# A change to a kernel

A Trainium2 kernel in raw Bass. Each change is traced through the code before it is run; then its result is given, and at the end why.

## The inputs

From the reference program:

~~~python
kernel_name = 'mk_lm_tower_d1_tok_ids768_r4_78cf5c'
~~~

The reference program's inputs, by name, type and shape:

~~~text
x: int32 [8, 512]
L0_tok_quantum_params: float32 [8000, 3, 6, 2]
L0_tok_post_w: float32 [192, 6]
L0_tok_post_b: float32 [192]
L0_attn_W_qkv: float32 [192, 576]
L0_attn_b_qkv: float32 [576]
L0_ffn_Wg: float32 [192, 8]
L0_ffn_W1: float32 [8, 192, 384]
L0_ffn_b1: float32 [8, 384]
L0_ffn_W2: float32 [8, 384, 192]
L0_ffn_b2: float32 [8, 192]
~~~

## The kernel

This version passes the check below. Parts that the changes do not touch are left out, as marked.

~~~python
import itertools
import math
from contextlib import ExitStack
import numpy as np
import concourse.bass as bass
from concourse import mybir
ALU = mybir.AluOpType
ACT = mybir.ActivationFunctionType
AX = mybir.AxisListType
F32 = mybir.dt.float32
I32 = mybir.dt.int32
U32 = mybir.dt.uint32
BF16 = mybir.dt.bfloat16
QUBITS = 6
LAYERS = 3
ANGLES = LAYERS * QUBITS * 2
EPS = 1e-5
ROUNDER = 1.5 * 2.0 ** 23
TWO_PI_HIGH = 6.28125
TWO_PI_LOW = 2 * math.pi - TWO_PI_HIGH
PI_BELOW = 3.1415925
CHUNK_BATCHES = (4, 4)
def build(nc, token_ids, angles, emb_two, emb_raw, qkv_w, gate_w, up_w, down_w, out):
    P = 128
    TOKENS = token_ids.shape[0] * token_ids.shape[1]
    BATCHES, SEQ = token_ids.shape
    D = qkv_w.shape[1] // 3
    D1 = D - P
    K1 = D1 + 1
    TILES = SEQ // P
    T = TOKENS // P
    E = gate_w.shape[1]
    HID = up_w.shape[1] // E
    HC = HID // P
    SCALE = 1.0 / math.sqrt(D)
    REGION = TOKENS + P
    STEP = 4
    BLOCKS = 2 * TOKENS // P + E - 1
    STEPS = -(-BLOCKS // STEP)
    ROWS = E * REGION + 2 * STEP * P
    RING = 4
    RESULTS = 8
    CHUNKS = len(CHUNK_BATCHES)
    LAST = [sum(CHUNK_BATCHES[:c + 1]) for c in range(CHUNKS)]
    TILE0 = [(LAST[c] - CHUNK_BATCHES[c]) * TILES for c in range(CHUNKS)]
    COUNT = [n * TILES for n in CHUNK_BATCHES]
    CT = max(COUNT)
    LATE = [LAST[c] - 2 for c in range(CHUNKS - 1)]
    USED = ANGLES - QUBITS
    F = P // TILES
    PU = QUBITS + 1
    UNIT = 2 * QUBITS + 3
    GATE = UNIT + 1
    SHARE, DEST = UNIT + 1, UNIT + 2
    SHIFT = QUBITS + 2
    routed = nc.dram_tensor("routed", (ROWS, F), F32, kind="Internal").ap()
    ids_view = token_ids.rearrange("b (p j) -> p b j", j=TILES)
    out_rows = out.rearrange("b s d -> (b s) d")
    out_view = out.rearrange("b (p j) d -> b p (j d)", j=TILES)
    ctx = ExitStack()
    with ctx:
        def sb(name, shape, dt=F32):
            return ctx.enter_context(nc.sbuf_tensor(name, shape, dt))
        def sem(name):
            return ctx.enter_context(nc.semaphore(name))
        ids = sb("ids", [P, BATCHES, TILES], I32)
        theta_all = sb("theta_all", [P, T, ANGLES])
        angle_stages = sb("angle_stages", [P, 3, CT, ANGLES])
        turns, turned, folded = [angle_stages[:, i] for i in range(3)]
        sine = sb("sine", [P, 2, USED, CT])
        cosine = sb("cosine", [P, 2, USED, CT])
        half_pi = sb("half_pi", [P, 1])
        def table(name, *dims):
            return sb(name, [P, int(np.prod(dims)) * CT]), dims
        bloch = table("bloch", QUBITS, 8)
        turn = table("turn", QUBITS, 3)
        turn_s = table("turn_s", QUBITS)
        step_m = table("step_m", QUBITS - 2, 8)
        chain = table("chain", QUBITS, 16)
        chain_q = table("chain_q", 4, 2, 2, 2)
        ends = table("ends", 6)
        tails = table("tails", 6)
        parity = table("parity", QUBITS - 1, 2)
        pair_b = table("pair_b", QUBITS - 2, 2, 3)
        pair_e = table("pair_e", QUBITS - 1, 9)
        pair_s = table("pair_s", QUBITS - 1, 2)
        pair_d = table("pair_d", QUBITS - 1, 3)
        first_h = table("first_h", 4)
        first_w = table("first_w", 2)
        last_r = table("last_r", 9)
        last_t = table("last_t", 8)
        last_v = table("last_v", 2)
        last_2 = table("last_2", 6)
        last_a = table("last_a", 3, 4)
        last_c = table("last_c", 2, 8)
        z_exp = table("z_exp", QUBITS)
        z_tmp = table("z_tmp", 2, QUBITS - 1)
        x_exp = table("x_exp", QUBITS)
        ev = sb("ev", [P, T, F])
        u = sb("u", [P, T, F])
        ident = sb("ident", [P, P])
        ones = sb("ones", [P, P])
        before_f = sb("before_f", [P, P])
        before = sb("before", [P, P], BF16)
        ones_b = sb("ones_b", [P, P], BF16)
        minus_half = sb("minus_half", [P, CT])
        blk_i = sb("blk_i", [P, BLOCKS], I32)
        blk = sb("blk", [P, BLOCKS])
        exp_i = sb("exp_i", [P, E], I32)
        exp_f = sb("exp_f", [P, E])
        pad_rows = sb("pad_rows", [P, REGION // P, F])
        gelu_ahead = sb("gelu_ahead", [P, 1])
        lift = sb("lift", [P, 2, D + 1])
        raw = sb("raw", [P, D + 2])
        wqkv0 = sb("wqkv0", [P, 3 * D])
        wqkv1 = sb("wqkv1", [K1, 3 * D])
        wg0 = sb("wg0", [P, E])
        wg1 = sb("wg1", [D1, E])
        up0 = sb("up0", [P, E, HID])
        up1 = sb("up1", [P, E, HID])
        lift_sum = sb("lift_sum", [P, 2])
        lift_mean = sb("lift_mean", [P, 2])
        lt0 = sb("lt0", [P, 2, P])
        lt1 = sb("lt1", [K1, 2, P])
        lqk0 = sb("lqk0", [P, 2, P])
        lqk1 = sb("lqk1", [D1, 2, P])
        m2 = sb("m2", [P, D])
        m2_sum = sb("m2_sum", [P, 1])
        m2_mean = sb("m2_mean", [P, 1])
        m2c = sb("m2c", [P, D + 1])
        mt0 = sb("mt0", [P, P])
        mt1 = sb("mt1", [K1, P])
        own_i = sb("own_i", [P, 1], I32)
        own = sb("own", [P, 1])
        feature = sb("feature", [P, F])
        spread0 = sb("spread0", [P, E, P])
        spread1 = sb("spread1", [K1, E, P])
        var2_w = sb("var2_w", [P, TILES, GATE + E])
        form_d = sb("form_d", [F, 2, E, E])
        form_w = sb("form_w", [P, 2, E, E])
        form_p = sb("form_p", [P, CT, 2, E, PU])
        form_s = sb("form_s", [P, CT, 2, E])
        up_all = sb("up_all", [P, HID])
        up_room = [up0[:, :, :].rearrange("p e h -> p (e h)"), 0]
        up_room_1 = [up1[:, :, :].rearrange("p e h -> p (e h)"), 0]
        angle_room = [angle_stages[:, :, :, :].rearrange("p a t f -> p (a t f)"), 0]
        def behind(room, pattern, **sizes):
            size = int(np.prod(list(sizes.values())))
            room[1] += size
            return room[0][:, room[1] - size:room[1]].rearrange(pattern, **sizes)
        down = sb("down", [P, E * HC * D])
        u_rep = sb("u_rep", [P, 2, TILES, TILES, F])
        w_rep = sb("w_rep", [P, 2, TILES, TILES, F])
        ge = behind(angle_room, "p (e m) -> p e m", e=E, m=BLOCKS)
        ge_w = behind(angle_room, "p (h e m) -> p h e m", h=2, e=E - 1, m=BLOCKS)
        var1_p = sb("var1_p", [P, CT, PU])
        var1_s = sb("var1_s", [P, CT])
        ve1 = sb("ve1", [P, CT])
        rs1 = sb("rs1", [P, CT])
        w = sb("w", [P, T, F])
        nmax = sb("nmax", [P, 2, TILES])
        wt = sb("wt", [P, 2, P])
        keys_t = sb("keys_t", [P, 3, SEQ])
        queries_t = sb("queries_t", [P, SEQ])
        prob = sb("prob", [P, TILES, SEQ])
        context_t = sb("context_t", [P, P])
        rinv = sb("rinv", [P, TILES])
        at = sb("at", [P, P])
        t2 = sb("t2", [P, TILES, GATE + E])
        var2_p = sb("var2_p", [P, TILES, GATE])
        var2_s = sb("var2_s", [P, TILES])
        ve2 = sb("ve2", [P, TILES])
        rs2 = sb("rs2", [P, TILES])
        top = sb("top", [P, TILES, E])
        top_i = sb("top_i", [P, TILES, E], U32)
        gap = sb("gap", [P, TILES])
        gap_2 = sb("gap_2", [P, TILES])
        gap_e = sb("gap_e", [P, TILES])
        gap_1 = sb("gap_1", [P, TILES])
        choice = sb("choice", [P, 2, 2, TILES])
        mask = sb("mask", [P, 2, 2, TILES, E])
        both = sb("both", [P, BATCHES + 1, TILES + 1, E], BF16)
        shared = sb("shared", [P, 2, TILES, E])
        slot_e = sb("slot_e", [P, 2, TILES, E])
        slot_r = sb("slot_r", [P, 2, TILES])
        slot = sb("slot", [P, BATCHES, 2, TILES], I32)
        rows = sb("rows", [P, BATCHES, 2, TILES, F])
        a2t = sb("a2t", [P, P])
        hres = sb("hres", [P, BATCHES, TILES * D])
        count_i = sb("count_i", [P, 3, E], I32)
        nblk_i = sb("nblk_i", [P, 3, E], I32)
        nblk = sb("nblk", [P, 3, E])
        seen = sb("seen", [P, 2, E])
        shared_last = sb("shared_last", [P, 3, E - 1])
        first_late = sb("first_late", [P, E - 1])
        cum = sb("cum", [P, 2, E])
        skip = sb("skip", [P, E])
        t_exp = sb("t_exp", [P, BLOCKS])
        t_skip = sb("t_skip", [P, BLOCKS])
        t_first = sb("t_first", [P, BLOCKS])
        t_i = sb("t_i", [P, 3, BLOCKS], I32)
        xb = behind(up_room_1, "p (r n f) -> p r n f", r=RING, n=STEP, f=F)
        y = behind(up_room_1, "p (n d) -> p n d", n=RESULTS, d=D)
        t_own = behind(up_room_1, "p (m x) -> p m x", m=BLOCKS, x=1)
        pick = behind(up_room, "p (r n f) -> p r n f", r=2, n=STEP, f=F)
        up_now = behind(up_room, "p (r h) -> p r h", r=2, h=HID)
        xt = behind(up_room, "p (x t) -> p x t", x=1, t=P)
        hid = behind(up_room, "p (n h) -> p n h", n=STEP, h=HID)
        bank_a = ctx.enter_context(nc.psum_tensor("bank_a", [P, TILES, 512], F32))
        bank_b = ctx.enter_context(nc.psum_tensor("bank_b", [P, 2, 512], F32))
        bank_c = ctx.enter_context(nc.psum_tensor("bank_c", [P, 512], F32))
        bank_d = ctx.enter_context(nc.psum_tensor("bank_d", [P, 512], F32))
        ids_in = sem("ids_in")
        angles_in = [sem(f"angles_in{c}") for c in range(CHUNKS)]
        small_in = sem("small_in")
        up_in = sem("up_in")
        down_in = sem("down_in")
        pads_ready = sem("pads_ready")
        pads_out = sem("pads_out")
        const_done = sem("const_done")
        dve_step = sem("dve_step")
        circuit_step = sem("circuit_step")
        ring_ready = sem("ring_ready")
        pair_step = sem("pair_step")
        pairs_done = sem("pairs_done")
        ident_done = sem("ident_done")
        ones_done = sem("ones_done")
        rows_clear = sem("rows_clear")
        reduced = sem("reduced")
        folded_done = sem("folded_done")
        trig_done = sem("trig_done")
        pool_step = sem("pool_step")
        centered = sem("centered")
        lift_done = sem("lift_done")
        lift_copied = sem("lift_copied")
        lifted_done = sem("lifted_done")
        lifted_copied = sem("lifted_copied")
        u_spread = sem("u_spread")
        w_spread = sem("w_spread")
        score_done = sem("score_done")
        score_spread = sem("score_spread")
        score_rep = sem("score_rep")
        weights_done = sem("weights_done")
        m2_centered = sem("m2_centered")
        m2t_done = sem("m2t_done")
        m2t_copied = sem("m2t_copied")
        gram_done = sem("gram_done")
        up_done = sem("up_done")
        up_copied = sem("up_copied")
        ev_done = sem("ev_done")
        var1_done = sem("var1_done")
        rs1_done = sem("rs1_done")
        u_done = sem("u_done")
        w_done = sem("w_done")
        keys_done = sem("keys_done")
        keys_copied = sem("keys_copied")
        wt_done = sem("wt_done")
        wt_copied = sem("wt_copied")
        s_done = sem("s_done")
        max_done = sem("max_done")
        w_rep_done = sem("w_rep_done")
        queries_done = sem("queries_done")
        queries_copied = sem("queries_copied")
        st_done = sem("st_done")
        exp_done = sem("exp_done")
        context_done = sem("context_done")
        context_copied = sem("context_copied")
        pv_done = sem("pv_done")
        pu_done = sem("pu_done")
        at_done = sem("at_done")
        at_copied = sem("at_copied")
        t2_done = sem("t2_done")
        t2_copied = sem("t2_copied")
        var2_done = sem("var2_done")
        rs2_done = sem("rs2_done")
        mask_done = sem("mask_done")
        rank_done = sem("rank_done")
        rank_read = sem("rank_read")
        gap_done = sem("gap_done")
        gap_exp = sem("gap_exp")
        gates_done = sem("gates_done")
        a2t_done = sem("a2t_done")
        a2t_copied = sem("a2t_copied")
        h2_done = sem("h2_done")
        h2_copied = sem("h2_copied")
        slot_done = sem("slot_done")
        scattered = sem("scattered")
        h2_out = sem("h2_out")
        count_done = sem("count_done")
        table_done = sem("table_done")
        order_done = sem("order_done")
        block_in = [sem(f"block_in{r}") for r in range(RING)]
        pick_done = sem("pick_done")
        picked = sem("picked")
        up_now_copied = sem("up_now_copied")
        xt_done = sem("xt_done")
        xt_copied = sem("xt_copied")
        hid_done = sem("hid_done")
        gelu_done = sem("gelu_done")
        y_mm = sem("y_mm")
        y_done = sem("y_done")
        added = [sem(f"added{n}") for n in range(RESULTS)]
        landed = sem("landed")
        passed = sem("passed")
        def blocks_of(s):
            return range(s * STEP, min(s * STEP + STEP, BLOCKS))
        def of(entry, n):
            tensor, dims = entry
            names = "abcd"[0:len(dims)]
            return tensor[:, 0:int(np.prod(dims)) * n].rearrange(
                f"p ({' '.join(names)} t) -> p {' '.join(names)} t", **dict(zip(names, dims)))
        def angle(table, c, layer, gate):
            first = (2 * layer + gate) * QUBITS
            return table[:, c % 2, first:first + QUBITS, 0:COUNT[c]]
        def sin_of(c, layer, gate):
            return angle(sine, c, layer, gate)
        def cos_of(c, layer, gate):
            return angle(cosine, c, layer, gate)
        def hold(eng):
            eng.sem_inc(passed, 1)
        block = ctx.enter_context(nc.Block())
        @block.sync
        def _(sp):
            sp.dma_start(ids[:, :, :], ids_view).then_inc(ids_in, 16)
            sp.dma_start(lift[:, :, :], emb_two).then_inc(small_in, 16)
            sp.dma_start(wqkv0[:, :], qkv_w[0:P, :]).then_inc(small_in, 16)
            sp.dma_start(wqkv1[:, :], qkv_w[P:D + 1, :]).then_inc(small_in, 16)
            sp.dma_start(raw[:, :], emb_raw).then_inc(small_in, 16)
            sp.dma_start(wg0[:, :], gate_w[0:P, :]).then_inc(small_in, 16)
            sp.dma_start(wg1[:, :], gate_w[P:D, :]).then_inc(small_in, 16)
            sp.dma_start(up0[:, :, :], up_w[0:P, :].rearrange("p (e h) -> p e h", e=E)).then_inc(up_in, 16)
            sp.dma_start(up1[0:K1, :, :], up_w[P:D + 1, :].rearrange("p (e h) -> p e h", e=E)).then_inc(up_in, 16)
            sp.wait_ge(ev_done, 1)
            sp.wait_ge(pads_ready, 2)
            for e in range(E):
                sp.dma_start(routed[e * REGION:(e + 1) * REGION, :].rearrange("(p n) f -> p n f", p=P),
                             pad_rows[:, :, :]).then_inc(pads_out, 16)
            sp.dma_start(routed[E * REGION:ROWS, :].rearrange("(p n) f -> p n f", p=P),
                         pad_rows[:, 0:2 * STEP, :]).then_inc(pads_out, 16)
            sp.dma_start(down[:, :], down_w).then_inc(down_in, 16)
            for b in range(BATCHES):
                sp.wait_ge(h2_copied, 2 * b + 2)
                sp.dma_start(out_view[b], hres[:, b, :]).then_inc(h2_out, 16)
            def load_block(m):
                row = sp.value_load(t_i[0:1, 0, m:m + 1], min_val=0, max_val=ROWS - P)
                sp.dma_start(xb[:, m // STEP % RING, m % STEP, :], routed[bass.ds(row, P), :]
                             ).then_inc(block_in[m // STEP % RING], 16)
            sp.sem_inc(landed, 1)
            sp.wait_ge(scattered, 16 * 2 * T)
            sp.wait_ge(table_done, 1)
            for m in range(RING * STEP):
                if m >= STEP or m % 2 == 0:
                    load_block(m)
            for m in range(BLOCKS):
                sp.wait_ge(added[m % RESULTS], 16 * (m // RESULTS) + 16)
                sp.sem_inc(landed, 1)
                if m + RING * STEP < BLOCKS:
                    load_block(m + RING * STEP)
            sp.wait_ge(h2_out, 16 * BATCHES)
        @block.gpsimd
        def _(pool):
            steps = [0]
            def step(instruction):
                steps[0] += 1
                instruction.then_inc(pool_step, 1)
            def join():
                pool.wait_ge(pool_step, steps[0])
            step(pool.memset(ident[:, :], 0.0))
            step(pool.iota(own_i[:, :], [[0, 1]], base=0, channel_multiplier=1))
            join()
            pool.affine_select(out=ident[:, :], in_=ident[:, :], compare_op=ALU.not_equal, fill=1.0, base=0,
                               pattern=[[-1, P]], channel_multiplier=1).then_inc(ident_done, 1)
            def gather_angles(first, last):
                for t in range(first, last):
                    b, j = divmod(t, TILES)
                    c = [b < n for n in LAST].index(True)
                    pool.indirect_dma_start(out=theta_all[:, t, :], out_offset=None, in_=angles,
                                            in_offset=bass.IndirectOffsetOnAxis(ids[:, b, j:j + 1], 0)
                                            ).then_inc(angles_in[c], 16)
            step(pool.memset(minus_half[:, :], -0.5))
            pool.wait_ge(ids_in, 16)
            gather_angles(0, T)
            psteps = [0]
            def pstep(instruction):
                psteps[0] += 1
                instruction.then_inc(pair_step, 1)
            def pjoin():
                pool.wait_ge(pair_step, psteps[0])
            def pair_strings(c):
                n = COUNT[c]
                r, t = of(bloch, n), of(turn, n)
                b, e, d2 = of(pair_b, n), of(pair_e, n), of(last_2, n)
                odd, tl = of(parity, n), of(tails, n)
                h, v = of(first_h, n), of(first_w, n)
                lr, lt, lv = of(last_r, n), of(last_t, n), of(last_v, n)
                la = of(last_a, n).rearrange("p k (x m) t -> p k x m t", x=2)
                lc = of(last_c, n)
                lcx = lc.rearrange("p k (x m z) t -> p k x m z t", x=2, m=2)
                s, d, x = of(pair_s, n), of(pair_d, n), of(x_exp, n)
                two, four = [P, 2, n], [P, 2, 2, n]
                pool.wait_ge(ring_ready, 1)
                pstep(pool.tensor_tensor(b[:, 3, :, 0], r[:, 0, 2:4], r[:, 1, 2:4], ALU.mult))
                pstep(pool.tensor_copy(b[:, 0:3, 0, 0], r[:, 3:6, 2]))
                pstep(pool.tensor_tensor(odd[:, 1:5:3, 1], r[:, 0:3:2, 1], r[:, 1:4:2, 1], ALU.mult))
                pstep(pool.tensor_copy(odd[:, 0, 1], r[:, 0, 1]))
                pstep(pool.tensor_tensor(h[:, 0:2], r[:, 1, 1:2].to_broadcast(two), r[:, 0, 2:4], ALU.mult))
                pstep(pool.tensor_tensor(h[:, 2:4], r[:, 1, 2:3].to_broadcast(two), r[:, 0, 1:4:2], ALU.mult))
                pstep(pool.tensor_tensor(e[:, 0, 0], r[:, 0, 2], r[:, 2, 2], ALU.mult))
                pstep(pool.tensor_tensor(e[:, 0, 5], r[:, 0, 3], r[:, 1, 3], ALU.mult))
                pstep(pool.tensor_tensor(e[:, 1:5, 6], r[:, 1:5, 1], r[:, 2:6, 2], ALU.mult))
                pstep(pool.tensor_copy(e[:, 1:5, 8], r[:, 2:6, 1]))
                pstep(pool.tensor_tensor(lr.rearrange("p (a b) t -> p a b t", a=3),
                                         t[:, 5].unsqueeze(2).to_broadcast([P, 3, 3, n]),
                                         t[:, 0].unsqueeze(1).to_broadcast([P, 3, 3, n]), ALU.mult))
                pstep(pool.tensor_tensor(d2[:, 0:2], t[:, 1, 0:1].to_broadcast(two), r[:, 2, 4:6], ALU.mult))
                pstep(pool.tensor_tensor(d2[:, 2:4], t[:, 1, 1:2].to_broadcast(two), r[:, 2, 2:4], ALU.mult))
                pstep(pool.tensor_tensor(d2[:, 4], sin_of(c, 1, 1)[:, 1], r[:, 2, 2], ALU.mult))
                pstep(pool.tensor_tensor(d2[:, 5], t[:, 1, 2], r[:, 2, 1], ALU.mult))
                pstep(pool.tensor_tensor(lv, r[:, 5, 1:4:2], tl[:, 0:1].to_broadcast(two), ALU.mult))
                pstep(pool.tensor_tensor(v, r[:, 2, 1:4:2], tl[:, 1:2].to_broadcast(two), ALU.mult))
                pjoin()
                pstep(pool.tensor_tensor(odd[:, 2, 1], odd[:, 1, 1], r[:, 2, 1], ALU.mult))
                pstep(pool.tensor_tensor(odd[:, 3, 1], odd[:, 1, 1], odd[:, 4, 1], ALU.mult))
                pstep(pool.tensor_tensor(b[:, 3, 1, 0], b[:, 3, 1, 0], odd[:, 4, 1], ALU.mult))
                pstep(pool.tensor_tensor(e[:, 1:5, 7], r[:, 2:6, 3], b[:, :, 0, 0], ALU.mult))
                pstep(pool.tensor_tensor(e[:, 0, 4], h[:, 1], r[:, 2, 2], ALU.mult))
                pstep(pool.tensor_tensor(la[:, 0], d2[:, 0:2].unsqueeze(1).to_broadcast(four),
                                         r[:, 1].rearrange("p (a b) t -> p a b t", a=2)[:, :, 2:4], ALU.mult))
                pstep(pool.tensor_tensor(la[:, 1, :, 0], d2[:, 2:5:2], r[:, 1, 3:8:4], ALU.mult))
                pstep(pool.tensor_tensor(la[:, 1, :, 1], d2[:, 3:4].to_broadcast(two), r[:, 1, 2:7:4], ALU.mult))
                pstep(pool.tensor_tensor(la[:, 2, :, 0], t[:, 1, 2:3].to_broadcast(two), r[:, 1, 1:4:2], ALU.mult))
                pstep(pool.tensor_tensor(la[:, 2, :, 1], d2[:, 5:6].to_broadcast(two), r[:, 1, 0:3:2], ALU.mult))
                pstep(pool.tensor_tensor(lt[:, 0], lr[:, 0], r[:, 5, 2], ALU.mult))
                pstep(pool.tensor_tensor(lt[:, 1:6:4], lr[:, 4:6], r[:, 5, 2:3].to_broadcast(two), ALU.mult))
                pstep(pool.tensor_tensor(lt[:, 2:7:4], lr[:, 1:3], lv[:, 1:2].to_broadcast(two), ALU.mult))
                pstep(pool.tensor_tensor(lt[:, 3], lr[:, 3], lv[:, 1], ALU.mult))
                pstep(pool.tensor_tensor(lt[:, 7], lr[:, 6], lv[:, 0], ALU.mult))
                pstep(pool.tensor_tensor(e[:, 0, 3:8:4], h[:, 0:3:2], v[:, 1:2].to_broadcast(two), ALU.mult))
                pstep(pool.tensor_tensor(e[:, 0, 1:7:5], r[:, 0:2, 3], v[:, 1:2].to_broadcast(two), ALU.mult))
                pstep(pool.tensor_tensor(e[:, 0, 2], h[:, 3], v[:, 0], ALU.mult))
                pstep(pool.tensor_tensor(e[:, 0, 8], r[:, 0, 1], v[:, 0], ALU.mult))
                pjoin()
                pstep(pool.tensor_scalar(b[:, 3, 1, 0], b[:, 3, 1, 0], -1.0, None, ALU.mult))
                pstep(pool.tensor_scalar(e[:, 0, 1:7:5], e[:, 0, 1:7:5], -1.0, None, ALU.mult))
                pstep(pool.tensor_tensor(b[:, 0:3, 1, 0], odd[:, 0:3, 1], r[:, 3:6, 2], ALU.mult))
                pstep(pool.tensor_tensor(b[:, :, :, 2], r[:, 2:6, 3].unsqueeze(2).to_broadcast([P, 4, 2, n]), odd[:, 0:4],
                                         ALU.mult))
                pstep(pool.tensor_tensor(lt[:, 1], lr[:, 8], lt[:, 1], ALU.subtract))
                pstep(pool.tensor_tensor(lt[:, 5], lr[:, 7], lt[:, 5], ALU.add))
                pstep(pool.tensor_tensor(la[:, 1], la[:, 1], la[:, 2], ALU.add))
                pstep(pool.tensor_tensor(lcx[:, 0], r[:, 0, 0:4].rearrange("p (x z) t -> p x z t", x=2).unsqueeze(2).to_broadcast(
                    [P, 2, 2, 2, n]), la[:, 0].unsqueeze(3).to_broadcast([P, 2, 2, 2, n]), ALU.mult))
                pjoin()
                pstep(pool.tensor_tensor(b[:, :, :, 1], r[:, 2:6, 1].unsqueeze(2).to_broadcast([P, 4, 2, n]), b[:, :, :, 0],
                                         ALU.mult))
                pstep(pool.tensor_tensor(e[:, 1:5, 6], e[:, 1:5, 6], b[:, :, 1, 0], ALU.mult))
                pstep(pool.tensor_tensor(lcx[:, 1, :, :, 0], r[:, 0, 1:6:4].unsqueeze(2).to_broadcast(four), la[:, 1], ALU.mult))
                pstep(pool.tensor_tensor(lcx[:, 1, :, :, 1], r[:, 0, 0:3:2].unsqueeze(2).to_broadcast(four), la[:, 1], ALU.mult))
                pjoin()
                for z in range(2):
                    pstep(pool.tensor_tensor(e[:, 1:5, 3 * z:3 * z + 3], r[:, 1:5, 2 + z].unsqueeze(2).to_broadcast(
                        [P, 4, 3, n]), b[:, :, z], ALU.mult))
                pstep(pool.tensor_tensor(lc[:, 0], lc[:, 0], lc[:, 1], ALU.add))
                pjoin()
# ... lines 465 to 485 left out
            def rstd1(c):
                pool.wait_ge(var1_done, c + 1)
                n = COUNT[c]
                pool.tensor_tensor(rs1[:, 0:n], ve1[:, 0:n], minus_half[:, 0:n], ALU.pow).then_inc(rs1_done, 1)
            def rstd2(b):
                pool.wait_ge(var2_done, b + 1)
                pool.tensor_tensor(rs2[:, :], ve2[:, :], minus_half[:, 0:TILES], ALU.pow).then_inc(rs2_done, 1)
            def scatter(b, k):
                pool.wait_ge(slot_done, b + 1)
                pool.wait_ge(gates_done, b + 1)
                hold(pool)
                for j in range(TILES):
                    pool.indirect_dma_start(
                        out=routed, out_offset=bass.IndirectOffsetOnAxis(slot[:, b, k, j:j + 1], 0),
                        in_=rows[:, b, k, j, :], in_offset=None).then_inc(scattered, 16)
            def constants():
                step(pool.iota(blk_i[:, :], [[1, BLOCKS]], base=0, channel_multiplier=0))
                step(pool.iota(exp_i[:, :], [[1, E]], base=0, channel_multiplier=0))
                pool.wait_ge(ones_done, 1)
                step(pool.affine_select(out=before_f[:, :], in_=ones[:, :], compare_op=ALU.is_gt, fill=0.0, base=0,
                                        pattern=[[1, P]], channel_multiplier=-1))
                pool.wait_ge(rows_clear, 1)
                step(pool.memset(rows[:, :, :, :, UNIT:UNIT + 1], 1.0))
                for k in range(2):
                    step(pool.iota(rows[:, :, k, :, DEST].bitcast(I32), [[SEQ, BATCHES], [1, TILES]], base=0,
                                   channel_multiplier=TILES))
                join()
                step(pool.tensor_copy(blk[:, :], blk_i[:, :]))
                step(pool.tensor_copy(exp_f[:, :], exp_i[:, :]))
                step(pool.tensor_copy(before[:, :], before_f[:, :]))
                join()
                pool.sem_inc(const_done, 1)
            join()
            constants()
            rstd1(0)
            pair_strings(1)
            rstd1(1)
            rstd2(0)
            pool.wait_ge(pads_out, 16 * (E + 1))
            for b in range(BATCHES):
                scatter(b, 0)
                if b + 1 < BATCHES:
                    rstd2(b + 1)
                scatter(b, 1)
            pool.wait_ge(h2_out, 16 * BATCHES)
            pool.wait_ge(order_done, 1)
            for m in range(BLOCKS):
                last_shared = pool.value_load(t_i[0:1, 1, m:m + 1], min_val=1, max_val=BLOCKS + 1)
                pool.wait_ge(y_done, m + 1)
                pool.wait_ge(landed, last_shared)
                hold(pool)
                pool.indirect_dma_start(
                    out=out_rows, out_offset=bass.IndirectOffsetOnAxis(
                        xb[:, m // STEP % RING, m % STEP, DEST:DEST + 1].bitcast(I32), 0),
                    in_=y[:, m % RESULTS, :], in_offset=None, bounds_check=TOKENS - 1,
                    oob_is_err=False, compute_op=ALU.add).then_inc(added[m % RESULTS], 16)
        @block.vector
        def _(dve):
            steps = [0]
            def step(instruction):
                steps[0] += 1
                instruction.then_inc(dve_step, 1)
            def join():
                dve.wait_ge(dve_step, steps[0])
            def quadrants(dst, src, width, done):
                for j in range(TILES):
                    r = slice(j * F, (j + 1) * F)
                    last = dve.tensor_copy(dst[r, j, :], src[r, 0:width])
                last.then_inc(done, 1)
            step(dve.memset(half_pi[:, :], math.pi / 2))
            dve.memset(ones[:, :], 1.0).then_inc(ones_done, 1)
            step(dve.memset(form_d[:, :, :, :], 0.0))
            step(dve.memset(ev[:, :, :], 0.0))
            step(dve.memset(u[:, :, :], 0.0))
            step(dve.memset(w[:, :, :], 0.0))
            step(dve.memset(var2_w[:, :, :], 0.0))
            join()
            step(dve.memset(ev[:, :, QUBITS:QUBITS + 1], 1.0))
            step(dve.memset(ev[:, :, UNIT:UNIT + 1], 1.0))
            step(dve.memset(u[:, :, PU:SHIFT + 1], 1.0))
            dve.wait_ge(ident_done, 1)
            dve.wait_ge(small_in, 16 * 6)
            step(dve.tensor_reduce(lift_sum[:, :], lift[:, :, 0:D], AX.X, ALU.add))
            join()
            step(dve.tensor_scalar(lift_mean[:, :], lift_sum[:, :], 1.0 / D, None, ALU.mult))
            join()
            for i in range(2):
                dve.tensor_scalar(lift[:, i, 0:D], lift[:, i, 0:D], lift_mean[:, i:i + 1], None, ALU.subtract
                                  ).then_inc(centered, 1)
            dve.wait_ge(lift_done, 1)
            dve.tensor_copy(lt0[:, :, :], bank_b[:, :, 0:P])
            dve.tensor_copy(lt1[:, :, :], bank_b[0:K1, :, P:2 * P]).then_inc(lift_copied, 1)
            csteps = [0]
            def cstep(instruction):
                csteps[0] += 1
                instruction.then_inc(circuit_step, 1)
            def cjoin():
                dve.wait_ge(circuit_step, csteps[0])
            def reduce_angles(c):
                n = COUNT[c]
                theta = theta_all[:, TILE0[c]:TILE0[c] + n, 0:USED]
                count, near, fold = [a[:, 0:n, 0:USED] for a in (turns, turned, folded)]
                dve.wait_ge(angles_in[c], 16 * n)
                cstep(dve.tensor_scalar(count, theta, 1 / (2 * math.pi), ROUNDER, ALU.mult, ALU.add))
                cjoin()
                cstep(dve.tensor_scalar(count, count, ROUNDER, None, ALU.subtract))
                cjoin()
                cstep(dve.scalar_tensor_tensor(theta, count, -TWO_PI_HIGH, theta, ALU.mult, ALU.add))
                cjoin()
                cstep(dve.scalar_tensor_tensor(theta, count, -TWO_PI_LOW, theta, ALU.mult, ALU.add))
                cjoin()
                dve.tensor_scalar(near, theta, PI_BELOW, -PI_BELOW, ALU.min, ALU.max).then_inc(reduced, 1)
                dve.wait_ge(reduced, c + 1)
                dve.scalar_tensor_tensor(fold, near, -1.0, near, ALU.mult, ALU.max).then_inc(folded_done, 1)
            def set_constants(n):
                cstep(dve.memset(of(bloch, n)[:, :, 0:7:6], 1.0))
                cstep(dve.memset(of(parity, n)[:, :, 0], 1.0))
                cstep(dve.memset(of(tails, n)[:, 4:6], 1.0))
                cstep(dve.memset(of(last_t, n)[:, 4], 0.0))
            def rotations(c):
                n = COUNT[c]
                r, t = of(bloch, n), of(turn, n)
                both_rows = [P, QUBITS, 2, n]
                if c > 0 and n != COUNT[c - 1]:
                    set_constants(n)
                dve.wait_ge(trig_done, 2 * c + 2)
                s0, c0 = sin_of(c, 0, 0), cos_of(c, 0, 0)
                cstep(dve.tensor_copy(r[:, :, 1:8:6], c0.unsqueeze(2).to_broadcast(both_rows)))
                cstep(dve.tensor_tensor(r[:, :, 2:5:2], s0.unsqueeze(2).to_broadcast(both_rows),
                                        cos_of(c, 0, 1).unsqueeze(2).to_broadcast(both_rows), ALU.mult))
                cstep(dve.tensor_tensor(r[:, :, 3], s0, sin_of(c, 0, 1), ALU.mult))
                cstep(dve.scalar_tensor_tensor(r[:, :, 5], s0, -1.0, sin_of(c, 0, 1), ALU.mult, ALU.mult))
                cstep(dve.tensor_scalar(of(turn_s, n), sin_of(c, 1, 0), -1.0, None, ALU.mult))
                cstep(dve.tensor_tensor(t[:, :, 0], cos_of(c, 1, 1), cos_of(c, 1, 0), ALU.mult))
                cstep(dve.tensor_scalar(t[:, :, 1], sin_of(c, 1, 1), -1.0, None, ALU.mult))
                cstep(dve.tensor_tensor(t[:, :, 2], cos_of(c, 1, 1), sin_of(c, 1, 0), ALU.mult))
            def chain_products(c, k):
                n = COUNT[c]
                f = of(chain, n)[:, k - 1].rearrange("p (a x z) t -> p a x z t", a=4, x=2)
                m = of(step_m, n)[:, k - 1].rearrange("p (x y z) t -> p x y z t", x=2, y=2)
                q = of(chain_q, n)
                cstep(dve.tensor_tensor(q[:, :, 1], f[:, :, 1].unsqueeze(2).to_broadcast([P, 4, 2, 2, n]),
                                        m[:, 1].unsqueeze(1).to_broadcast([P, 4, 2, 2, n]), ALU.mult))
                for z in range(2):
                    cstep(dve.tensor_tensor(q[:, :, 0, :, z], f[:, :, 0, 1 - z].unsqueeze(2).to_broadcast([P, 4, 2, n]),
                                            m[:, 0, :, z].unsqueeze(1).to_broadcast([P, 4, 2, n]), ALU.mult))
            def chain_sum(c, k):
                n = COUNT[c]
                q = of(chain_q, n).rearrange("p a x y z t -> p a x (y z) t")
                cstep(dve.tensor_tensor(of(chain, n)[:, k].rearrange("p (a s) t -> p a s t", a=4), q[:, :, 0], q[:, :, 1],
                                        ALU.add))
            def matrices(c):
                n = COUNT[c]
                r, t, m = of(bloch, n), of(turn, n), of(step_m, n)
                first = of(chain, n)[:, 0].rearrange("p (a f x z) t -> p a f x z t", a=2, f=2, x=2)
                r1 = r[:, 1].rearrange("p (a x z) t -> p a x z t", a=2, x=2)
                c2 = cos_of(c, 1, 0)
                b, e = of(pair_b, n), of(pair_e, n)
                d = of(last_2, n)
                cjoin()
                cstep(dve.tensor_tensor(m[:, :, 0:4], c2[:, 1:5].unsqueeze(2).to_broadcast([P, 4, 4, n]), r[:, 2:6, 0:4],
                                        ALU.mult))
                cstep(dve.tensor_tensor(m[:, :, 4:8], of(turn_s, n)[:, 1:5].unsqueeze(2).to_broadcast([P, 4, 4, n]),
                                        r[:, 2:6, 4:8], ALU.mult))
                cstep(dve.tensor_tensor(
                    first[:, :, 0], r[:, 0, 0:4].rearrange("p (a z) t -> p a z t", a=2).unsqueeze(2).to_broadcast(
                        [P, 2, 2, 2, n]), r1, ALU.mult))
                cstep(dve.tensor_tensor(first[:, :, 1, :, 0], r[:, 0, 1:6:4].unsqueeze(2).to_broadcast([P, 2, 2, n]),
                                        r1[:, :, :, 0], ALU.mult))
                cstep(dve.tensor_tensor(first[:, :, 1, :, 1], r[:, 0, 0:5:4].unsqueeze(2).to_broadcast([P, 2, 2, n]),
                                        r1[:, :, :, 1], ALU.mult))
                cstep(dve.tensor_tensor(b[:, 3, :, 0], r[:, 0, 2:4], r[:, 1, 2:4], ALU.mult))
                cstep(dve.tensor_copy(b[:, 0:3, 0, 0], r[:, 3:6, 2]))
                cstep(dve.tensor_tensor(of(parity, n)[:, 1:5:3, 1], r[:, 0:3:2, 1], r[:, 1:4:2, 1], ALU.mult))
                cstep(dve.tensor_copy(of(parity, n)[:, 0, 1], r[:, 0, 1]))
                cstep(dve.tensor_tensor(of(tails, n)[:, 0:3:2], r[:, 3:5, 1], r[:, 4:6, 1], ALU.mult))
                cstep(dve.tensor_copy(of(tails, n)[:, 3], r[:, 5, 1]))
                cstep(dve.tensor_tensor(of(first_h, n)[:, 0:2], r[:, 1, 1:2].to_broadcast([P, 2, n]), r[:, 0, 2:4], ALU.mult))
                cstep(dve.tensor_tensor(of(first_h, n)[:, 2:4], r[:, 1, 2:3].to_broadcast([P, 2, n]), r[:, 0, 1:4:2],
                                        ALU.mult))
                cstep(dve.tensor_tensor(e[:, 0, 0], r[:, 0, 2], r[:, 2, 2], ALU.mult))
                cstep(dve.tensor_tensor(e[:, 0, 5], r[:, 0, 3], r[:, 1, 3], ALU.mult))
                cstep(dve.tensor_tensor(e[:, 1:5, 6], r[:, 1:5, 1], r[:, 2:6, 2], ALU.mult))
                cstep(dve.tensor_copy(e[:, 1:5, 8], r[:, 2:6, 1]))
                cstep(dve.tensor_tensor(of(last_r, n).rearrange("p (a b) t -> p a b t", a=3),
                                        t[:, 5].unsqueeze(2).to_broadcast([P, 3, 3, n]),
                                        t[:, 0].unsqueeze(1).to_broadcast([P, 3, 3, n]), ALU.mult))
                cstep(dve.tensor_tensor(d[:, 0:2], t[:, 1, 0:1].to_broadcast([P, 2, n]), r[:, 2, 4:6], ALU.mult))
# ... lines 674 to 775 left out
            def expectations(c):
# ... lines 777 to 794 left out
                cjoin()
                dve.tensor_tensor(ev[:, TILE0[c]:TILE0[c] + n, 0:QUBITS].rearrange("p t q -> p q t"), z, x,
                                  ALU.subtract).then_inc(ev_done, 1)
            def chain_start(c):
# ... lines 799 to 820 left out
            def chain_link(c, k):
                cjoin()
                chain_products(c, k)
                cjoin()
                chain_sum(c, k)
# ... lines 826 to 850 left out
            def both_ends(c):
                n = COUNT[c]
                cjoin()
                dve.wait_ge(pairs_done, 1)
                dve.tensor_tensor(ev[:, TILE0[c]:TILE0[c] + n, 0:QUBITS].rearrange("p t q -> p q t"), of(z_exp, n),
                                  of(x_exp, n), ALU.subtract).then_inc(ev_done, 1)
            circuit_parts = (rotations, matrices, strings, pairs, sums, expectations)
# ... lines 858 to 893 left out
            def diagonal(tensor, m):
                a = tensor[:, :, :]
                return bass.AP(a.tensor, a.offset, [[a.ap[0][0], m], [P + GATE, E], [1, GATE]])
# ... lines 897 to 901 left out
            def weights():
                dve.wait_ge(gram_done, 1)
                quadrants(var2_w, bank_d, GATE + E, weights_done)
                dve.wait_ge(score_rep, 1)
                for i, scale in enumerate((SCALE, 1.0 / D)):
                    dve.tensor_scalar(form_w[:, i],
                                      bank_b[:, 1, i * E * E:(i + 1) * E * E].rearrange("p (a f) -> p a f", a=E),
                                      scale, None, ALU.mult).then_inc(weights_done, 1)
            def form(c, i, m):
                n = COUNT[c]
                tiles = slice(TILE0[c], TILE0[c] + n)
                step(dve.tensor_tensor(
                    form_p[:, 0:n, i, 0:m], ev[:, tiles, 0:PU].unsqueeze(2).to_broadcast([P, n, m, PU]),
                    form_w[:, i, 0:m, 0:PU].unsqueeze(1).to_broadcast([P, n, m, PU]), ALU.mult))
                join()
                step(dve.tensor_reduce(form_s[:, 0:n, i, 0:m], form_p[:, 0:n, i, 0:m], AX.X, ALU.add))
                join()
            def variance1(c):
                n = COUNT[c]
                tiles = slice(TILE0[c], TILE0[c] + n)
                dve.wait_ge(ev_done, c + 1)
                dve.wait_ge(weights_done, 3)
# ... lines 924 to 930 left out
            def features(c):
                n = COUNT[c]
                tiles = slice(TILE0[c], TILE0[c] + n)
                scale = rs1[:, 0:n].unsqueeze(2).to_broadcast([P, n, PU])
                dve.wait_ge(rs1_done, c + 1)
# ... lines 936 to 941 left out
            def row_max(b, h):
                dve.wait_ge(s_done, 2 * b + h + 1)
                dve.tensor_reduce(nmax[:, b % 2, 2 * h:2 * h + 2], bank_a[:, 0:2, :], AX.X, ALU.max, negate=True
                                  ).then_inc(max_done, 1)
            def spread_max(b):
                dve.wait_ge(max_done, 2 * b + 2)
                if b >= 2:
                    dve.wait_ge(queries_done, b - 1)
                dve.tensor_copy(w_rep[:, b % 2, :, :, SHIFT],
                                nmax[:, b % 2, :].unsqueeze(2).to_broadcast([P, TILES, TILES])).then_inc(w_rep_done, 1)
            def context(b):
                dve.wait_ge(pv_done, b + 1)
                pu = bank_c[:, 0:P].rearrange("p (j f) -> p j f", f=F)[:, :, 0:E]
                step(dve.reciprocal(rinv[:, :], pu[:, :, PU]))
                join()
                dve.tensor_tensor(ev[:, b * TILES:(b + 1) * TILES, PU:UNIT], pu,
                                  rinv[:, :].unsqueeze(2).to_broadcast([P, TILES, E]), ALU.mult).then_inc(pu_done, 1)
# ... lines 959 to 1011 left out
            def normed(b):
                dve.wait_ge(rs2_done, b + 1)
                dve.tensor_tensor(gap_2[:, :], gap[:, :], rs2[:, :], ALU.mult).then_inc(gap_done, 1)
                step(dve.tensor_tensor(
                    rows[:, b, :, :, 0:UNIT], ev[:, b * TILES:(b + 1) * TILES, 0:UNIT].unsqueeze(1).to_broadcast(
                        [P, 2, TILES, UNIT]),
                    rs2[:, :].unsqueeze(1).unsqueeze(3).to_broadcast([P, 2, TILES, UNIT]), ALU.mult))
# ... lines 1019 to 1095 left out
            def expert_of(s):
                if s >= 2:
                    dve.wait_ge(picked, s - 1)
                n = len(blocks_of(s))
                dve.tensor_tensor(pick[:, s % 2, 0:n], feature[:, :].unsqueeze(1).to_broadcast([P, n, F]),
                                  t_own[:, s * STEP:s * STEP + n].to_broadcast([P, n, F]), ALU.mult
                                  ).then_inc(pick_done, 1)
# ... lines 1103 to 1132 left out
            def weighted(m):
                dve.wait_ge(y_mm, m + 1)
                if m >= RESULTS:
                    dve.wait_ge(added[m % RESULTS], 16 * (m // RESULTS))
                dve.tensor_scalar(y[:, m % RESULTS, :], bank_b[:, m % 2, 0:D],
                                  xb[:, m // STEP % RING, m % STEP, SHARE:SHARE + 1], None, ALU.mult).then_inc(y_done, 1)
            for m in range(BLOCKS):
                weighted(m)
                if m % STEP == 1 and m // STEP + 2 < STEPS:
                    expert_of(m // STEP + 2)
        @block.scalar
        def _(act):
# ... lines 1145 to 1154 left out
            def up_copy():
                act.wait_ge(up_done, 1)
                act.copy(up_all[:, :], bank_a[:, 0, 0:HID]).then_inc(up_copied, 1)
            def keys_copy(b):
                act.wait_ge(keys_done, b + 1)
                act.copy(keys_t[:, b % 3, :], bank_d[:, :]).then_inc(keys_copied, 1)
            def wt_copy(b):
                act.wait_ge(wt_done, b + 1)
                act.copy(wt[:, b % 2, :], bank_a[:, 3, 0:P]).then_inc(wt_copied, 1)
            def queries_copy(b):
                act.wait_ge(queries_done, b + 1)
                act.copy(queries_t[:, :], bank_d[:, :]).then_inc(queries_copied, 1)
            def at_copy(b):
                act.wait_ge(at_done, b + 1)
                act.copy(at[:, :], bank_a[:, 2, 0:P]).then_inc(at_copied, 1)
            def a2t_copy(b):
                act.wait_ge(a2t_done, b + 1)
                act.copy(a2t[:, :], bank_a[:, 3, 0:P]).then_inc(a2t_copied, 1)
            def softmax(b, h):
                act.wait_ge(st_done, 2 * b + h + 1)
                if b > 0:
                    act.wait_ge(context_done, b)
                act.activation(prob[:, 2 * h:2 * h + 2, :], bank_b[:, :, :], ACT.Exp).then_inc(exp_done, 1)
            def context_copy(b):
                act.wait_ge(context_done, b + 1)
                act.copy(context_t[:, :], bank_c[:, 0:P]).then_inc(context_copied, 1)
            def h2_copy(b, h):
                act.wait_ge(h2_done, 2 * b + h + 1)
                act.copy(hres[:, b, 2 * h * D:2 * (h + 1) * D].rearrange("p (n d) -> p n d", n=2),
                         bank_a[:, 2:4, 0:D]).then_inc(h2_copied, 1)
            def chunk_of(b):
                return [b < n for n in LAST].index(True)
            def spread_u(b):
                act.wait_ge(u_done, chunk_of(b) + 1)
                if b >= 2:
                    act.wait_ge(keys_done, b - 1)
                act.copy(u_rep[:, b % 2, :, :, 0:SHIFT + 1],
                         u[:, b * TILES:(b + 1) * TILES, 0:SHIFT + 1].unsqueeze(2).to_broadcast(
                             [P, TILES, TILES, SHIFT + 1])).then_inc(u_spread, 1)
            def spread_w(b):
                act.wait_ge(w_done, chunk_of(b) + 1)
                if b >= 2:
                    act.wait_ge(queries_done, b - 1)
                act.copy(w_rep[:, b % 2, :, :, 0:E],
                         w[:, b * TILES:(b + 1) * TILES, 0:E].unsqueeze(2).to_broadcast([P, TILES, TILES, E])
                         ).then_inc(w_spread, 1)
            def gap_exponent(b):
                act.wait_ge(gap_done, b + 1)
                if b > 0:
                    act.wait_ge(gates_done, b)
                act.activation(gap_e[:, :], gap_2[:, :], ACT.Exp).then_inc(gap_exp, 1)
# ... lines 1206 to 1211 left out
            for i in range(-2, BATCHES + 4):
# ... lines 1213 to 1217 left out
                if 4 <= i:
                    h2_copy(i - 4, 0)
                if -2 < i < BATCHES - 2 and not late:
                    spread_u(i + 2)
                if 0 <= i + 1 < BATCHES:
# ... lines 1223 to 1225 left out
                if 4 <= i:
                    h2_copy(i - 4, 1)
                if i + 2 < BATCHES and not late:
                    wt_copy(i + 2)
                    keys_copy(i + 2)
# ... lines 1231 to 1245 left out
            def gelu(m):
                s, n = divmod(m, STEP)
                act.wait_ge(hid_done, s + 1)
                if m >= STEP:
                    act.wait_ge(y_mm, m - STEP + 1)
                act.activation(hid[:, n, :], bank_a[:, n, 0:HID], ACT.Gelu).then_inc(gelu_done, 1)
            def xt_copy(s):
                act.wait_ge(xt_done, s + 1)
                if s > 0:
                    act.wait_ge(hid_done, s)
                act.copy(xt[:, 0, :], bank_d[:, 0:P]).then_inc(xt_copied, 1)
            def up_now_copy(s):
                act.wait_ge(picked, s + 1)
                if s >= 2:
                    act.wait_ge(hid_done, s - 1)
                act.copy(up_now[:, s % 2, :], bank_c[:, 0:HID]).then_inc(up_now_copied, 1)
# ... lines 1262 to 1269 left out
            for m in range(BLOCKS):
                s, n = divmod(m, STEP)
                gelu(m)
                if n == 1 and s + 1 < STEPS:
                    xt_copy(s + 1)
                if n == STEP - 1 and s + 2 < STEPS:
                    up_now_copy(s + 2)
        @block.tensor
        def _(pe):
# ... lines 1279 to 1314 left out
            def flat(tensor, b):
                return tensor[:, b * TILES:(b + 1) * TILES, :].rearrange("p j f -> p (j f)")
# ... lines 1317 to 1326 left out
            def factor(b):
                pe.wait_ge(w_done, [b < n for n in LAST].index(True) + 1)
                if b > 0:
                    pe.wait_ge(wt_copied, b)
                if b >= 6:
                    pe.wait_ge(h2_copied, 2 * (b - 5))
                pe.transpose(bank_a[:, 3, 0:P], flat(w, b), ident[:, :]).then_inc(wt_done, 1)
            def queries(b):
                pe.wait_ge(w_spread, b + 1)
                pe.wait_ge(w_rep_done, b + 1)
                pe.wait_ge(keys_copied, min(b + 2, BATCHES))
                for j in range(TILES):
                    mm = pe.transpose(bank_d[:, j * P:(j + 1) * P],
                                      w_rep[:, b % 2, j, :, :].rearrange("p g f -> p (g f)"), ident[:, :])
                mm.then_inc(queries_done, 1)
# ... lines 1342 to 1379 left out
            def merged(b):
                pe.wait_ge(context_copied, b + 1)
                pe.transpose(bank_c[:, 0:P], context_t[:, :], ident[:, :]).then_inc(pv_done, 1)
            def a_transpose(b):
                pe.wait_ge(pu_done, b + 1)
                if b > 0:
                    pe.wait_ge(t2_copied, b)
                if b >= 3:
                    pe.wait_ge(h2_copied, 2 * (b - 2))
                pe.transpose(bank_a[:, 2, 0:P], flat(ev, b), ident[:, :]).then_inc(at_done, 1)
            def gram(b):
                pe.wait_ge(at_copied, b + 1)
                pe.matmul(bank_a[:, 2, 2 * P:2 * P + TILES * (GATE + E)], at[:, :],
                          var2_w[:, :, :].rearrange("p j f -> p (j f)"), start=True, stop=True).then_inc(t2_done, 1)
# ... lines 1394 to 1409 left out
            def a2_transpose(b):
                pe.wait_ge(gates_done, b + 1)
                pe.wait_ge(wt_copied, min(b + 6, BATCHES))
                if b > 0:
                    pe.wait_ge(h2_copied, 2 * b)
                pe.transpose(bank_a[:, 3, 0:P], flat(ev, b), ident[:, :]).then_inc(a2t_done, 1)
# ... lines 1416 to 1426 left out
            for i in range(-2, BATCHES + 4):
# ... lines 1428 to 1437 left out
                if 1 <= i <= BATCHES:
                    merged(i - 1)
                if i + 2 < BATCHES and not late:
                    factor(i + 2)
                    keys(i + 2)
# ... lines 1443 to 1458 left out
            def block_transpose(s):
                pe.wait_ge(block_in[s % RING], 16 * (STEP * (s // RING) + len(blocks_of(s))))
                if s > 0:
                    pe.wait_ge(xt_copied, s)
                pe.transpose(bank_d[:, 0:P], xb[:, s % RING, :, :].rearrange("p n f -> p (n f)"), ident[:, :]
                             ).then_inc(xt_done, 1)
            def pick_up(s):
                pe.wait_ge(pick_done, s + 1)
                if s > 0:
                    pe.wait_ge(up_now_copied, s)
                pe.matmul(bank_c[:, 0:HID], pick[:, s % 2].rearrange("p n f -> p (n f)"), up_all[:, :],
                          start=True, stop=True).then_inc(picked, 1)
# ... lines 1471 to 1481 left out
            def down_proj(m):
                first = pe.value_load(t_i[0:1, 2, m:m + 1], min_val=0, max_val=(E - 1) * HC * D)
                pe.wait_ge(gelu_done, m + 1)
                if m >= 2:
                    pe.wait_ge(y_done, m - 1)
                for c in range(HC):
                    mm = pe.matmul(bank_b[:, m % 2, 0:D], hid[:, m % STEP, c * P:(c + 1) * P], down[:, bass.ds(first + c * D, D)],
                                   start=(c == 0), stop=(c == HC - 1))
                mm.then_inc(y_mm, 1)
# ... lines 1491 to 1499 left out
            for m in range(BLOCKS):
                s, n = divmod(m, STEP)
                down_proj(m)
                if n == 0 and s + 1 < STEPS:
                    block_transpose(s + 1)
                if n == 1 and s + 1 < STEPS:
                    up_proj(s + 1)
                if n == 2 and s + 2 < STEPS:
                    pick_up(s + 2)
def kernel(x, L0_tok_quantum_params, L0_tok_post_w, L0_tok_post_b, L0_attn_W_qkv, L0_attn_b_qkv, L0_ffn_Wg,
# ... lines 1510 to 1515 left out
    experts, _, hidden = L0_ffn_W1.shape
# ... lines 1517 to 1544 left out
    for name in arrays:
        arrays[name] = np.ascontiguousarray(arrays[name])
        aps.append(nc.dram_tensor(name, arrays[name].shape, mybir.dt.from_np(arrays[name].dtype),
                                  kind="ExternalInput").ap())
    out = nc.dram_tensor("out", (x.shape[0], x.shape[1], embed), F32, kind="ExternalOutput").ap()
# ... lines 1550 to 1553 left out
~~~

## The check

Each version is built for the chip and then run in the instruction-level simulator with its race detector on. The run must end, and the outputs must be finite and agree with the reference within bounds. A version can fail by a data race, a semaphore race, a deadlock, NaN or inf, wrong values, a read of memory that it has not written, or a refusal by the build. The simulator fills memory that was never written with NaN and refuses most reads of bytes that still belong to an earlier tile.

## Change 1, to the kernel above

~~~diff
--- before.py
+++ after.py
@@ -39,6 +39,7 @@
     STEPS = -(-BLOCKS // STEP)
     ROWS = E * REGION + 2 * STEP * P
     RING = 4
+    AHEAD = 2
     RESULTS = 8
     CHUNKS = len(CHUNK_BATCHES)
     LAST = [sum(CHUNK_BATCHES[:c + 1]) for c in range(CHUNKS)]
@@ -374,6 +375,8 @@
                 for t in range(first, last):
                     b, j = divmod(t, TILES)
                     c = [b < n for n in LAST].index(True)
+                    if t >= TILE0[1] + AHEAD:
+                        pool.wait_ge(angles_in[c], 16 * (t - AHEAD + 1 - TILE0[c]))
                     pool.indirect_dma_start(out=theta_all[:, t, :], out_offset=None, in_=angles,
                                             in_offset=bass.IndirectOffsetOnAxis(ids[:, b, j:j + 1], 0)
                                             ).then_inc(angles_in[c], 16)
~~~

### Trace

1. The diff, hunk by hunk.
 - Hunk one adds the Python constant `AHEAD = 2` beside `RING`. It touches no buffer, bank or semaphore.
 - Hunk two adds `pool.wait_ge(angles_in[c], 16 * (t - AHEAD + 1 - TILE0[c]))` inside `gather_angles`, before the indirect DMA, for `t >= TILE0[1] + AHEAD`. It touches `angles_in[1]` and the gpsimd queue.

2. Numbers. `bank_d` is 512 columns wide and is copied whole into `keys_t[:, b % 3, :]`, whose width is SEQ, so SEQ = 512 and TILES = 4. `CHUNK_BATCHES = (4, 4)` gives BATCHES = 8, T = 32, LAST = [4, 8], TILE0 = [0, 16] and COUNT = [16, 16]. The threshold is 16 + 2 = 18.

3. Names. `AHEAD` is a plain integer bound in `build` before `gather_angles` is called, and `TILE0` is built before it too. For t from 18 to 31, b = t // 4 runs from 4 to 7, so `[b < n for n in LAST].index(True)` gives 1. Every new wait is therefore on `angles_in[1]`, never on `angles_in[0]`.

4. Values by hand. At t = 0 to 15 there is no wait, and each DMA adds 16 to `angles_in[0]`. At t = 16 and 17 there is no wait, and each adds 16 to `angles_in[1]`. At t = 18 the wait is for 16 * (18 - 1 - 16) = 16, with 32 issued. At t = 24 it is for 16 * 7 = 112, with 8 * 16 = 128 issued. At t = 31 it is for 16 * 14 = 224, with 15 * 16 = 240 issued.

5. Can the new wait hang? Each value asked for is 16 below the amount already issued on the same queue ahead of the wait. The gathers need only `ids_in`, already waited for by `pool.wait_ge(ids_in, 16)`. Their destinations `theta_all[:, t, :]` are distinct slices that no earlier step holds back. The sum always arrives, so deadlock is out.

6. Does the added delay on gpsimd upset anyone? `constants()` and `rstd1(0)` now start after the issue of t = 31, held up by at most the landing of t = 29. Vector's first chunk waits only for `angles_in[0]` to reach 256, and nothing ahead of the gathers depends on a later pool signal. `ident_done` is raised before the gathers, so PE and Vector can proceed. Only time is lost.

7. Is the data still ordered for its reader? `reduce_angles(1)` does `dve.wait_ge(angles_in[c], 16 * n)` with n = 16, so 256. That equals all sixteen gathers of the chunk, so no partial sum can meet it. The reads of `theta_all` stay covered.

8. Which increments can meet the wait at t = 18? The formula is aimed at gather 16: "the oldest of two has landed". Gathers 16 and 17 are both in flight, both with `.then_inc(angles_in[c], 16)`, with no wait between them. Is the sum 16 necessarily gather 16's own? The Trainium skill states that a DMA's 16 is made of separate +1 writes from SDMA engines that finish independently, and that two DMAs sharing a semaphore in flight let a wait for the first pass on the second's early completions. It also says that DMAs on one queue are not ordered among themselves. So 16 can come from gather 16 alone, from gather 17 alone, or from a mixture.

9. Does a later trip repair this? At t = 19 the wait is for 32, with gathers 16, 17 and 18 issued, a total of 48. Gather 17 need not be complete when 18 is issued, since the wait at 18 was possibly met by it in part. At t = 31 the wait is for 224 out of 240, so any 224 of those increments suffice. All fourteen new waits have this form: one gather's worth of slack.

10. Contrast with the other printed DMA waits. `small_in` waits for 16 * 6, all six; `scattered` for 16 * 2 * T, all; `pads_out` for 16 * (E + 1), all. `block_in` has a semaphore per ring slot and waits for every load of that step. `added` has one per result slot, and `weighted` waits for the previous add on a slot before a new one can be issued there. None of these lets a smaller target be met by a further increment, so the new waits introduce the pattern to the printed code.

11. Is memory harmed? The wait guards no read or write; it only throttles issue. Values, NaN and data races are therefore unlikely, and the last full wait still covers the data. The fault is in the semaphore itself.

12. Weighing. Deadlock, wrong data and naming close by steps 3, 5 and 7. What remains is step 8: from t = 18 a wait that different outstanding DMA increments can meet, on every schedule by construction. The forecast is a semaphore race reported on `angles_in[1]`. The remaining doubt is that a detector could tolerate a wait which protects no data.

Verdict before the run: it fails with a semaphore race (chance of passing: 14 in 100).

### Result

The version failed with a semaphore race.

~~~text
SemaphoreRace: Pool (I-1267) waits for semaphore $102 angles_in1 >= 16, which can be met by Pool (I-1261) (incremented it to 16) and also by Pool (I-1264) (incremented it to 32): on hardware the wait may pass after either.
~~~

## Trying a fix

Step 8 found this: the message's `angles_in1 >= 16` is the Pool wait before gather 18, and I-1261 and I-1264 fit gathers 16 and 17. Each in-flight slot needs its own semaphore, waited to its full issued count; Vector must wait for both slots.

~~~diff
--- before.py
+++ after.py
@@ -214,4 +214,5 @@
         ids_in = sem("ids_in")
         angles_in = [sem(f"angles_in{c}") for c in range(CHUNKS)]
+        angles_lane = [angles_in[1]] + [sem(f"angles_lane{r}") for r in range(1, AHEAD)]
         small_in = sem("small_in")
         up_in = sem("up_in")
@@ -376,9 +377,13 @@
                     b, j = divmod(t, TILES)
                     c = [b < n for n in LAST].index(True)
-                    if t >= TILE0[1] + AHEAD:
-                        pool.wait_ge(angles_in[c], 16 * (t - AHEAD + 1 - TILE0[c]))
+                    lane = angles_in[c]
+                    if t >= TILE0[1]:
+                        k = t - TILE0[1]
+                        lane = angles_lane[k % AHEAD]
+                        if k >= AHEAD:
+                            pool.wait_ge(lane, 16 * (k // AHEAD))
                     pool.indirect_dma_start(out=theta_all[:, t, :], out_offset=None, in_=angles,
                                             in_offset=bass.IndirectOffsetOnAxis(ids[:, b, j:j + 1], 0)
-                                            ).then_inc(angles_in[c], 16)
+                                            ).then_inc(lane, 16)
             step(pool.memset(minus_half[:, :], -0.5))
             pool.wait_ge(ids_in, 16)
@@ -589,5 +594,9 @@
                 theta = theta_all[:, TILE0[c]:TILE0[c] + n, 0:USED]
                 count, near, fold = [a[:, 0:n, 0:USED] for a in (turns, turned, folded)]
-                dve.wait_ge(angles_in[c], 16 * n)
+                if c == 0:
+                    dve.wait_ge(angles_in[c], 16 * n)
+                else:
+                    for r in range(AHEAD):
+                        dve.wait_ge(angles_lane[r], 16 * len(range(r, n, AHEAD)))
                 cstep(dve.tensor_scalar(count, theta, 1 / (2 * math.pi), ROUNDER, ALU.mult, ALU.add))
                 cjoin()
~~~

Before gather 18 the wait for 16 on lane 0 can be met only by gather 16; before gather 31 lane 1 asks for 112, exactly its seven earlier gathers. Vector waits for 128 on each lane, which covers all sixteen gathers. One semaphore is added. The main risk is a left-out line that still expects 256 on `angles_in[1]`, which now stops at 128; the printed reader is mended, so this is unlikely. Chance of passing: 93 in 100.

The patched version passed the check.

The run confirms that the race is gone, that the run ends and that the outputs agree; it was not run on a chip. The patch cures the fault: gather t now waits for gather t - 2 itself, so the window of two stays and nothing of the change is given up. The forecast's risk was a guess at left-out lines; no line waiting for 256 on `angles_in[1]` showed itself. The printed lines show no other place to mend.

## Why change 1 failed

The deciding rule is the Trainium skill's: DMAs in flight together on one semaphore can fill each other's count, so a wait for less than their sum does not show which of them has landed. Before the change no wait stood between the gathers, and each chunk's reader waited for its full 256.

On a chip the wait can pass before gather 16 has landed, so "at most two in flight" is not kept. No data hangs on it: the slices of `theta_all` are distinct.

The trace in hindsight. The forecast was right, and step 8 decided it. The counts in steps 4, 7 and 9 hold when recounted: 16 at t = 18, 112 of 128 at t = 24, 224 of 240 at t = 31, fourteen new waits, 256 for the reader. The result settles the doubt in step 12: the detector does object to a wait that protects no data. Step 11's finding that memory is not harmed agrees with the code, but the failing version was not run past this error. The patched version passed with the same window of two.

To carry over. When a wait is added to limit DMAs in flight on a shared semaphore, look at every increment of that semaphore that the wait is not meant to count. Such an increment is safe if it is ordered after the wait or after the increments that the wait counts; if it is ordered after neither, it can meet the wait. To keep a window of several DMAs in flight, use one semaphore per in-flight slot.
